# A change to a kernel

A Trainium2 kernel in raw Bass. Each change is traced through the code before it is run; then its result is given, and at the end why.

## The inputs

From the reference program:

~~~python
kernel_name = 'mk_dlrm_tower_d1_rec_r8_39d510'
~~~

The reference program's inputs, by name, type and shape:

~~~text
r_dense_features: float32 [512, 128]
ids: int32 [512, 26]
tbl_0: float32 [1250, 128]
tbl_1: float32 [1000, 128]
tbl_2: float32 [1000, 128]
tbl_3: float32 [125000, 128]
tbl_4: float32 [1250, 128]
tbl_5: float32 [12500, 128]
tbl_6: float32 [1250, 128]
tbl_7: float32 [12500, 128]
tbl_8: float32 [1250, 128]
tbl_9: float32 [1250, 128]
tbl_10: float32 [1250, 128]
tbl_11: float32 [1250, 128]
tbl_12: float32 [1000, 128]
tbl_13: float32 [1000, 128]
tbl_14: float32 [1000, 128]
tbl_15: float32 [12500, 128]
tbl_16: float32 [1250, 128]
tbl_17: float32 [1250, 128]
tbl_18: float32 [1000, 128]
tbl_19: float32 [1000, 128]
tbl_20: float32 [1250, 128]
tbl_21: float32 [12500, 128]
tbl_22: float32 [12500, 128]
tbl_23: float32 [12500, 128]
tbl_24: float32 [1000, 128]
tbl_25: float32 [1000, 128]
W_top1: float32 [607, 512]
b_top1: float32 [512]
W_top2: float32 [512, 256]
b_top2: float32 [256]
W_top3: float32 [256, 1]
~~~

## The kernel

This version passes the check below.

~~~python
from contextlib import ExitStack
import concourse.bass as bass
from concourse import mybir
F32 = mybir.dt.float32
F32R = mybir.dt.float32r
I32 = mybir.dt.int32
U32 = mybir.dt.uint32
ALU = mybir.AluOpType
ACT = mybir.ActivationFunctionType
def bass_dlrm_tower(nc, ids, dense, tables, small_ids, small_tables, w1_pairs, w1_dense, w2, params, out):
    P = 128
    B, D = dense.shape
    NT = len(tables)
    NL = len(small_tables)
    F = NT + NL + 1
    TILES = B // P
    SLOT = 32
    NS = P // SLOT
    NQ = P // NS
    HALF = (F - 1) // 2
    KP = w1_pairs.shape[0]
    NKP = w1_pairs.shape[1]
    H1 = w1_pairs.shape[2]
    H2 = w2.shape[2]
    J1, J2 = H1 // P, H2 // P
    GF = 4
    groups = [list(range(a, min(a + GF, NT))) for a in range(0, NT, GF)]
    NG = len(groups)
    QC = 8
    NCH = NQ // QC
    QB = 4
    KR = 125
    LK = [tbl.shape[0] // KR for tbl in small_tables]
    LKMAX = max(LK)
    RAW, OH = 3, 8
    WARM = 14
    assert LK[0] - 1 <= OH
    assert all(k * KR == tbl.shape[0] for k, tbl in zip(LK, small_tables))
    def onehots_before(i):
        return sum(k - 1 for k in LK[:i])
    with ExitStack() as ctx:
        def sb(name, shape, dt=F32):
            return ctx.enter_context(nc.sbuf_tensor(name, shape, dt))
        def psum(name, shape):
            return ctx.enter_context(nc.psum_tensor(name, shape, F32))
        def sem(name):
            return ctx.enter_context(nc.semaphore(name))
        ids_sb = sb("ids_sb", [P, TILES, NT], I32)
        x_sb = sb("x_sb", [P, TILES, D])
        rows = sb("rows", [P, 2, NT, D])
        small_ids_sb = sb("small_ids_sb", [P, RAW, B], I32)
        table_sb = sb("table_sb", [P, RAW, LKMAX, D])
        table_hi = sb("table_hi", [P, 2, LKMAX, D], F32R)
        table_lo = sb("table_lo", [P, 2, LKMAX, D], F32R)
        onehot = sb("onehot", [P, OH, B], F32R)
        distance = sb("distance", [P, B])
        onehot_act = sb("onehot_act", [P, 2, B], F32R)
        neg_row_no = sb("neg_row_no", [P, len(set(LK)), LKMAX])
        one = sb("one", [P, 1])
        row_no_i = sb("row_no_i", [P, len(set(LK)), LKMAX], I32)
        row_no = sb("row_no", [P, len(set(LK)), LKMAX])
        ident = sb("ident", [P, P])
        featT = sb("featT", [P, TILES, NQ, NS, SLOT])
        xT = sb("xT", [P, TILES, P])
        gram = sb("gram", [P, 2, NQ, F])
        gramT = sb("gramT", [P, 2, F + HALF, SLOT])
        pairs = sb("pairs", [P, 2, F, HALF])
        pairsT = sb("pairsT", [P, 2, NKP, P])
        w1p_sb = sb("w1p_sb", [P, NKP, H1])
        w1d_sb = sb("w1d_sb", [P, 2, H1])
        w1x = sb("w1x", [P, H1])
        w2_sb = sb("w2_sb", [P, J1, H2])
        par_sb = sb("par_sb", [P, J1 + J2 + J2])
        h1T = sb("h1T", [P, 2, J1, P])
        h2T = sb("h2T", [P, 2, J2, P])
        y_sb = sb("y_sb", [1, P, TILES])
        tr_ps = psum("tr_ps", [P, 2, GF, P])
        gram_ps = psum("gram_ps", [P, 2, 2, 512])
        mlp_ps = psum("mlp_ps", [P, 2, 512])
        ids_in, x_in, w1p_in, w1d_in, w2_in, par_in = map(sem, (
            "ids_in", "x_in", "w1p_in", "w1d_in", "w2_in", "par_in"))
        rows_in = [[sem(f"rows_in_{t}_{g}") for g in range(NG)] for t in range(TILES)]
        ident_zero, ident_ready, pad_zero = sem("ident_zero"), sem("ident_ready"), sem("pad_zero")
        w1x_ready = sem("w1x_ready")
        table_in = [sem(f"table_in_{i}") for i in range(NL)]
        small_ids_in = [sem(f"small_ids_in_{i}") for i in range(NL)]
        iota_done, row_no_ready = sem("iota_done"), sem("row_no_ready")
        hi_ready, lo_ready, onehot_made = sem("hi_ready"), sem("lo_ready"), sem("onehot_made")
        one_ready, distance_made, act_onehot_made = sem("one_ready"), sem("distance_made"), sem("act_onehot_made")
        onehot_used, lookup_stored = sem("onehot_used"), sem("lookup_stored")
        tr_done = sem("tr_done")
        tr_stored = sem("tr_stored")
        gram_done = sem("gram_done")
        diag_act, diag_dve = sem("diag_act"), sem("diag_dve")
        gramT_ready, pairs_ready = sem("gramT_ready"), sem("pairs_ready")
        pairsT_done, pairsT_ready = sem("pairsT_done"), sem("pairsT_ready")
        h1_done, h1_ready = sem("h1_done"), sem("h1_ready")
        h2_done, h2_ready = sem("h2_done"), sem("h2_ready")
        y_done, y_ready, y_out = sem("y_done"), sem("y_ready"), sem("y_out")
        LAST = TILES - 1
        def h1_block(t, j):
            if t == LAST:
                return (tr_ps[:, 0, 0, :], tr_ps[:, 1, 0, :], gram_ps[:, 0, 0, 0:P], gram_ps[:, 0, 1, 0:P])[j]
            return mlp_ps[:, j % 2, (j // 2) * P:(j // 2 + 1) * P]
        def pairs_block(t, c):
            if t == LAST:
                return (mlp_ps[0:KP, 1, 0:P], gram_ps[0:KP, 1, 0, 0:P], gram_ps[0:KP, 1, 1, 0:P])[c]
            return mlp_ps[0:KP, 1, c * P:(c + 1) * P]
        def turn(t, g):
            return 1 + t * NG + g
        slot_ends = {LAST - 2: (NG - 2, NG - 2, NG, NG), LAST - 1: (1, NG - 2, NG - 1, NG)}
        def turns_in(t, slot):
            ends = (0,) + slot_ends.get(t, (NG, NG, NG, NG))
            return [g for g in range(ends[slot], ends[slot + 1]) if t < LAST and turn(t + 1, g) > NL]
        block = ctx.enter_context(nc.Block())
        @block.sync
        def _(sp):
            def small_table(i):
                if i >= RAW:
                    sp.wait_ge(lo_ready, i - RAW + 1)
                    sp.wait_ge(onehot_made, onehots_before(i - RAW + 1))
                    sp.wait_ge(act_onehot_made, i - RAW + 1)
                every = bass.AP(small_ids.tensor, small_ids[i:i + 1, :].offset, [[0, P], [1, B]])
                sp.dma_start(small_ids_sb[:, i % RAW, :], every).then_inc(small_ids_in[i], 16)
                src = small_tables[i].rearrange("(p k) d -> p k d", p=KR)
                for part in (slice(0, KR // 16 * 16), slice(KR // 16 * 16, KR)):
                    sp.dma_start(table_sb[part, i % RAW, 0:LK[i], :], src[part]).then_inc(table_in[i], 16)
            sp.dma_start(ids_sb[:, :, :], ids.rearrange("(p t) f -> p t f", t=TILES)).then_inc(ids_in, 16)
            small_table(0)
            small_table(1)
            sp.dma_start(x_sb[:, :, :], dense.rearrange("(p t) d -> p t d", t=TILES)).then_inc(x_in, 16)
            for i in range(2, NL):
                small_table(i)
            sp.dma_start(par_sb[:, :], params).then_inc(par_in, 16)
            sp.dma_start(w1d_sb[:, :, :], w1_dense).then_inc(w1d_in, 16)
            sp.dma_start(w1p_sb[0:KP, :, :], w1_pairs).then_inc(w1p_in, 16)
            sp.dma_start(w2_sb[:, :, :], w2).then_inc(w2_in, 16)
            sp.wait_ge(y_ready, TILES)
            sp.dma_start(out.rearrange("(a p t) o -> a p (t o)", a=1, t=TILES), y_sb[:, :, :]).then_inc(y_out, 16)
            sp.wait_ge(y_out, 16)
        @block.gpsimd
        def _(pool):
            nc.gpsimd.memset(ident[:, :], 0.0).then_inc(ident_zero, 1)
            pool.wait_ge(ident_zero, 1)
            nc.gpsimd.affine_select(out=ident[:, :], in_=ident[:, :], compare_op=ALU.not_equal, fill=1.0,
                                    base=0, pattern=[[-1, P]], channel_multiplier=1).then_inc(ident_ready, 1)
            for m, n in enumerate(sorted(set(LK))):
                last = nc.gpsimd.iota(row_no_i[:, m, :], pattern=[[1, LKMAX]], base=0, channel_multiplier=n)
            last.then_inc(iota_done, 1)
            pool.wait_ge(ids_in, 16)
            for t in range(TILES):
                for g, fs in enumerate(groups):
                    if t >= 2:
                        pool.wait_ge(tr_done, turn(t - 2, g) + 1)
                    for f in fs:
                        pool.indirect_dma_start(
                            out=rows[:, t % 2, f, :], out_offset=None, in_=tables[f][:, :],
                            in_offset=bass.IndirectOffsetOnAxis(ap=ids_sb[:, t, f:f + 1].bitcast(U32), axis=0),
                        ).then_inc(rows_in[t][g], 16)
        def store_features(copy, t, g, n):
            fs = groups[g]
            src = tr_ps[:, n % 2, 0:len(fs), :].rearrange("d f (s q) -> d f s q", s=NS)
            dst = featT[:, t, :, :, 1 + fs[0]:2 + fs[-1]].rearrange("d q s f -> d f s q")
            return copy(dst, src)
        def store_diagonal(copy, t, c, s):
            src = gram_ps[SLOT * s:SLOT * (s + 1), (t * NCH + c) % 2, :, 0:QB * NS * F]
            src = src.rearrange("p b (q r g) -> p b q r g", q=QB, r=NS)[:, :, :, s, :]
            dst = gram[SLOT * s:SLOT * (s + 1), t % 2, c * QC:(c + 1) * QC, :]
            return copy(dst.rearrange("p (b q) g -> p b q g", q=QB), src)
        @block.scalar
        def _(act):
            def features(t, g):
                n = turn(t, g)
                act.wait_ge(tr_done, n + 1)
                store_features(nc.scalar.copy, t, g, n).then_inc(tr_stored, 1)
            def diagonals(t, c):
                act.wait_ge(gram_done, t * NCH + c + 1)
                if c == 0 and t >= 2:
                    act.wait_ge(gramT_ready, 2 * (t - 1))
                for s in (0, 1):
                    last = store_diagonal(nc.scalar.copy, t, c, s)
                last.then_inc(diag_act, 1)
            def hidden1(t):
                if t >= 2:
                    act.wait_ge(h2_done, J2 * (t - 1))
                for j in range(J1):
                    act.wait_ge(h1_done, t * J1 + j + 1)
                    nc.scalar.activation(h1T[:, t % 2, j, :], h1_block(t, j), ACT.Relu,
                                         bias=par_sb[:, j:j + 1]).then_inc(h1_ready, 1)
            def hidden2(t):
                if t >= 2:
                    act.wait_ge(y_done, t - 1)
                for j in range(J2):
                    act.wait_ge(h2_done, t * J2 + j + 1)
                    nc.scalar.activation(h2T[:, t % 2, j, :], mlp_ps[:, j, 0:P], ACT.Relu,
                                         bias=par_sb[:, J1 + j:J1 + j + 1]).then_inc(h2_ready, 1)
            def result(t):
                act.wait_ge(y_done, t + 1)
                nc.scalar.copy(y_sb[0:1, :, t], mlp_ps[0:1, 0, 0:P]).then_inc(y_ready, 1)
            def high_part(i):
                act.wait_ge(table_in[i], 32)
                if i >= 2:
                    act.wait_ge(onehot_used, onehots_before(i - 1))
                half = LK[i] // 2
                for ks in (slice(0, half), slice(half, LK[i])):
                    nc.scalar.copy(table_hi[0:KR, i % 2, ks, :],
                                   table_sb[0:KR, i % RAW, ks, :]).then_inc(hi_ready, 1)
            def last_onehot(i):
                act.wait_ge(small_ids_in[i], 16)
                k, kind = LK[i] - 1, sorted(set(LK)).index(LK[i])
                if i == 0:
                    act.wait_ge(row_no_ready, 2)
                    act.wait_ge(one_ready, 1)
                else:
                    act.wait_ge(act_onehot_made, i)
                nc.scalar.activation(distance[0:KR, :], small_ids_sb[0:KR, i % RAW, :], ACT.Abs,
                                     bias=neg_row_no[0:KR, kind, k:k + 1]).then_inc(distance_made, 1)
                act.wait_ge(distance_made, i + 1)
                nc.scalar.activation(onehot_act[0:KR, i % 2, :], distance[0:KR, :], ACT.Relu, scale=-1.0,
                                     bias=one[0:KR, :]).then_inc(act_onehot_made, 1)
            def store_lookup(i):
                act.wait_ge(onehot_used, onehots_before(i + 1))
                dst = featT[:, :, :, :, 1 + NT + i].rearrange("d t q s -> d t s q")
                src = gram_ps[:, i % 2, 0, :].rearrange("d (t s q) -> d t s q", t=TILES, s=NS)
                nc.scalar.copy(dst, src).then_inc(lookup_stored, 1)
            high_part(0)
            last_onehot(0)
            for i in range(NL):
                if i + 1 < NL:
                    high_part(i + 1)
                    last_onehot(i + 1)
                store_lookup(i)
                if i == 0:
                    act.wait_ge(tr_done, 1)
                    nc.scalar.copy(featT[:, :, :, :, 0].rearrange("d t q s -> d t s q"),
                                   tr_ps[:, 0, :, :].rearrange("d t (s q) -> d t s q", s=NS))
                    nc.scalar.copy(xT[:, :, :], tr_ps[:, 0, :, :]).then_inc(tr_stored, 1)
                if i > 0:
                    features((i - 1) // NG, (i - 1) % NG)
            features((NL - 1) // NG, (NL - 1) % NG)
            for g in range(NG):
                if turn(0, g) > NL:
                    features(0, g)
            act.wait_ge(par_in, 16)
            for t in range(TILES):
                for c in range(NCH - 1):
                    diagonals(t, c)
                if 1 <= t < LAST:
                    hidden1(t - 1)
                for g in turns_in(t, 0):
                    features(t + 1, g)
                diagonals(t, NCH - 1)
                for g in turns_in(t, 1):
                    features(t + 1, g)
                if t >= 1:
                    hidden2(t - 1)
                for g in turns_in(t, 2):
                    features(t + 1, g)
                if t >= 1:
                    result(t - 1)
                for g in turns_in(t, 3):
                    features(t + 1, g)
                if t == LAST - 1:
                    hidden1(t)
            hidden1(LAST)
            hidden2(LAST)
            result(LAST)
        @block.vector
        def _(dve):
            def diagonals(t, c):
                dve.wait_ge(gram_done, t * NCH + c + 1)
                for s in (2, 3):
                    last = store_diagonal(nc.vector.tensor_copy, t, c, s)
                last.then_inc(diag_dve, 1)
            def arrange_pairs(t):
                dve.wait_ge(diag_dve, NCH * (t + 1))
                dve.wait_ge(diag_act, NCH * (t + 1))
                src = gram[:, t % 2, :, :].rearrange("p q g -> p g q")
                nc.vector.transpose(gramT[:, t % 2, 0:F, :], src).then_inc(gramT_ready, 1)
                dve.wait_ge(gramT_ready, 2 * t + 1)
                if t >= 2:
                    dve.wait_ge(pairsT_done, NKP * (t - 1))
                flat = gramT[:, t % 2, :, :].rearrange("p g f -> p (g f)")
                FC = F // NKP
                for c in range(NKP):
                    if c > 0:
                        dve.wait_ge(gramT_ready, 2 * t + 2)
                    diag = bass.AP(flat.tensor, flat.offset + SLOT + c * FC * (SLOT + 1),
                                   [list(flat.ap[0]), [SLOT + 1, FC], [SLOT, HALF]])
                    nc.vector.tensor_copy(pairs[:, t % 2, c * FC:(c + 1) * FC, :], diag).then_inc(pairs_ready, 1)
                    if c == 0:
                        nc.vector.transpose(gramT[:, t % 2, F:F + HALF, :], src[:, 0:HALF, :]).then_inc(gramT_ready, 1)
            def pairs_turned(t):
                if t >= 2:
                    dve.wait_ge(h1_done, J1 * (t - 1))
                for c in range(NKP):
                    dve.wait_ge(pairsT_done, NKP * t + (c + 1 if t == LAST else NKP))
                    nc.vector.tensor_copy(pairsT[0:KP, t % 2, c, :], pairs_block(t, c)).then_inc(pairsT_ready, 1)
            def low_part(i):
                dve.wait_ge(hi_ready, 2 * (i + 1))
                if i >= 2:
                    dve.wait_ge(onehot_used, onehots_before(i - 1))
                nc.vector.tensor_tensor(table_lo[0:KR, i % 2, 0:LK[i], :], table_sb[0:KR, i % RAW, 0:LK[i], :],
                                        table_hi[0:KR, i % 2, 0:LK[i], :].bitcast(F32),
                                        ALU.subtract).then_inc(lo_ready, 1)
            def onehots(i):
                dve.wait_ge(small_ids_in[i], 16)
                kind = sorted(set(LK)).index(LK[i])
                for k in range(LK[i] - 1):
                    n = onehots_before(i) + k
                    if n >= OH:
                        dve.wait_ge(onehot_used, n - OH + 1)
                    nc.vector.tensor_scalar(onehot[0:KR, n % OH, :], small_ids_sb[0:KR, i % RAW, :],
                                            row_no[0:KR, kind, k:k + 1], None,
                                            ALU.is_equal).then_inc(onehot_made, 1)
            nc.vector.memset(one[:, :], 1.0).then_inc(one_ready, 1)
            nc.vector.memset(featT[:, :, :, :, F:SLOT], 0.0).then_inc(pad_zero, 1)
            dve.wait_ge(iota_done, 1)
            nc.vector.tensor_copy(row_no[:, :, :], row_no_i[:, :, :]).then_inc(row_no_ready, 1)
            nc.vector.tensor_scalar(neg_row_no[:, :, :], row_no_i[:, :, :], -1.0, None,
                                    ALU.mult).then_inc(row_no_ready, 1)
            dve.wait_ge(row_no_ready, 1)
            onehots(0)
            low_part(0)
            for i in range(1, NL):
                low_part(i)
                onehots(i)
            dve.wait_ge(w1d_in, 16)
            nc.vector.tensor_tensor(w1x[:, :], w1d_sb[:, 0, :], w1d_sb[:, 1, :], ALU.add).then_inc(w1x_ready, 1)
            for t in range(TILES):
                for c in range(NCH):
                    diagonals(t, c)
                    if 1 <= t < LAST and c == 1:
                        pairs_turned(t - 1)
                arrange_pairs(t)
                if t >= LAST - 1:
                    pairs_turned(t)
        @block.tensor
        def _(pe):
            def turn_features(t, g):
                n = turn(t, g)
                pe.wait_ge(rows_in[t][g], 16 * len(groups[g]))
                if n >= 2:
                    pe.wait_ge(tr_stored, n - 1)
                for i, f in enumerate(groups[g]):
                    last = nc.tensor.transpose(tr_ps[:, n % 2, i, :], rows[:, t % 2, f, :], ident[:, :])
                last.then_inc(tr_done, 1)
            def gram_chunk(t, c):
                m = t * NCH + c
                if m >= 2:
                    pe.wait_ge(diag_act, m - 1)
                    pe.wait_ge(diag_dve, m - 1)
                for i in range(QC):
                    q = c * QC + i
                    four = featT[:, t, q, :, :]
                    dst = gram_ps[:, m % 2, i // QB, (i % QB) * NS * F:(i % QB + 1) * NS * F]
                    last = nc.tensor.matmul(dst.rearrange("p (s f) -> p s f", s=NS),
                                            four.rearrange("d s f -> d (s f)"), four[:, :, 0:F],
                                            start=True, stop=True)
                last.then_inc(gram_done, 1)
            def turn_pairs(t):
                if t >= 1:
                    pe.wait_ge(h2_ready, J2 * t)
                flat = pairs[:, t % 2, :, :].rearrange("p f k -> p (f k)")
                for c in range(NKP):
                    pe.wait_ge(pairs_ready, NKP * t + c + 1)
                    nc.tensor.transpose(pairs_block(t, c), flat[:, c * KP:(c + 1) * KP],
                                        ident[:, :]).then_inc(pairsT_done, 1)
            def layer1_dense(t, j):
                nc.tensor.matmul(h1_block(t, j), w1x[:, j * P:(j + 1) * P], xT[:, t, :], start=True, stop=False)
            def layer1_pairs(t, j, c):
                last = nc.tensor.matmul(h1_block(t, j), w1p_sb[0:KP, c, j * P:(j + 1) * P],
                                        pairsT[0:KP, t % 2, c, :], start=False, stop=(c == NKP - 1))
                if c == NKP - 1:
                    last.then_inc(h1_done, 1)
            def layer1(t):
                pe.wait_ge(pairsT_ready, NKP * (t + 1))
                if t >= 1:
                    pe.wait_ge(y_ready, t)
                for j in range(J1):
                    if j >= 2:
                        pe.wait_ge(h1_ready, t * J1 + j - 1)
                    layer1_dense(t, j)
                    for c in range(NKP):
                        layer1_pairs(t, j, c)
            def layer1_last(t):
                for c in range(NKP):
                    pe.wait_ge(pairsT_ready, NKP * t + c + 1)
                    for j in range(J1):
                        layer1_pairs(t, j, c)
            def layer2_product(t, j, c):
                last = nc.tensor.matmul(mlp_ps[:, j, 0:P], w2_sb[:, c, j * P:(j + 1) * P],
                                        h1T[:, t % 2, c, :], start=(c == 0), stop=(c == J1 - 1))
                if c == J1 - 1:
                    last.then_inc(h2_done, 1)
            def layer2(t):
                for j in range(J2):
                    pe.wait_ge(h1_ready, t * J1 + J1 - 1 + j)
                    for c in range(J1):
                        if j == 0 and c == J1 - 1:
                            pe.wait_ge(h1_ready, (t + 1) * J1)
                        layer2_product(t, j, c)
            def layer2_last(t):
                pe.wait_ge(y_ready, t)
                for c in range(J1):
                    pe.wait_ge(h1_ready, t * J1 + c + 1)
                    for j in range(J2):
                        layer2_product(t, j, c)
            def layer3(t):
                for c in range(J2):
                    pe.wait_ge(h2_ready, t * J2 + c + 1)
                    last = nc.tensor.matmul(mlp_ps[0:1, 0, 0:P], par_sb[:, J1 + J2 + c:J1 + J2 + c + 1],
                                            h2T[:, t % 2, c, :], start=(c == 0), stop=(c == J2 - 1))
                last.then_inc(y_done, 1)
            def lookup(i):
                if i >= 2:
                    pe.wait_ge(lookup_stored, i - 1)
                pe.wait_ge(hi_ready, 2 * i + 1 if i == 0 else 2 * (i + 1))
                bank = gram_ps[:, i % 2, 0, :]
                last_k = LK[i] - 1
                def product(part, k, rows_of_k, start=False, stop=False):
                    return nc.tensor.matmul(bank, part[0:KR, i % 2, k, :], rows_of_k[0:KR], start=start, stop=stop)
                def made_by_dve(k):
                    n = onehots_before(i) + k
                    pe.wait_ge(onehot_made, n + 1)
                    return onehot[:, n % OH, :]
                def made_by_act():
                    pe.wait_ge(act_onehot_made, i + 1)
                    return onehot_act[:, i % 2, :]
                if i == 0:
                    for k in range(last_k):
                        if k == LK[0] // 2:
                            pe.wait_ge(hi_ready, 2)
                        product(table_hi, k, made_by_dve(k), start=(k == 0))
                    product(table_hi, last_k, made_by_act())
                    pe.wait_ge(lo_ready, 1)
                    product(table_lo, last_k, made_by_act())
                else:
                    product(table_hi, last_k, made_by_act(), start=True)
                    pe.wait_ge(lo_ready, i + 1)
                    product(table_lo, last_k, made_by_act())
                for k in range(last_k):
                    if i > 0:
                        product(table_hi, k, made_by_dve(k))
                    product(table_lo, k, made_by_dve(k), stop=(k == last_k - 1)).then_inc(onehot_used, 1)
            pe.wait_ge(ident_ready, 1)
            for i in range(WARM):
                nc.tensor.matmul(gram_ps[:, 1, 1, 0:P], ident[:, :], ident[:, :], start=True, stop=True)
            for i in range(NL):
                lookup(i)
                if i == 0:
                    pe.wait_ge(x_in, 16)
                    for t in range(TILES):
                        last = nc.tensor.transpose(tr_ps[:, 0, t, :], x_sb[:, t, :], ident[:, :])
                    last.then_inc(tr_done, 1)
                if i > 0:
                    turn_features((i - 1) // NG, (i - 1) % NG)
            turn_features((NL - 1) // NG, (NL - 1) % NG)
            for g in range(NG):
                if turn(0, g) > NL:
                    turn_features(0, g)
            pe.wait_ge(pad_zero, 1)
            pe.wait_ge(lookup_stored, NL)
            pe.wait_ge(w1x_ready, 1)
            pe.wait_ge(w1p_in, 16)
            pe.wait_ge(w2_in, 16)
            pe.wait_ge(par_in, 16)
            for t in range(TILES):
                pe.wait_ge(tr_stored, turn(t, NG - 1) + 1)
                gram_chunk(t, 0)
                gram_chunk(t, 1)
                if 1 <= t < LAST:
                    turn_pairs(t - 1)
                for c in range(2, NCH - 1):
                    gram_chunk(t, c)
                if 1 <= t < LAST:
                    layer1(t - 1)
                for g in turns_in(t, 0):
                    turn_features(t + 1, g)
                gram_chunk(t, NCH - 1)
                for g in turns_in(t, 1):
                    turn_features(t + 1, g)
                if t >= 1:
                    layer2(t - 1)
                for g in turns_in(t, 2):
                    turn_features(t + 1, g)
                if t == LAST:
                    pe.wait_ge(diag_act, NCH * TILES - 1)
                    pe.wait_ge(diag_dve, NCH * TILES - 1)
                    for j in range(J1):
                        layer1_dense(LAST, j)
                    turn_pairs(LAST)
                if t >= 1:
                    layer3(t - 1)
                if t == LAST - 1:
                    turn_pairs(t)
                for g in turns_in(t, 3):
                    turn_features(t + 1, g)
                if t == LAST - 1:
                    layer1(t)
            layer1_last(LAST)
            layer2_last(LAST)
            layer3(LAST)
def kernel(**inputs):
    import numpy as np
    import concourse.bacc as bacc
    from concourse.bass_utils import run_bass_kernel_spmd
    P = 128
    NT = 26
    SMALL = 8
    F = NT + 1
    HALF = (F - 1) // 2
    D = inputs["r_dense_features"].shape[1]
    w1 = np.asarray(inputs["W_top1"])
    H1 = w1.shape[1]
    H2 = inputs["W_top2"].shape[1]
    by_size = sorted(range(NT), key=lambda f: inputs[f"tbl_{f}"].shape[0])
    small, large = sorted(by_size[:SMALL]), sorted(by_size[SMALL:])
    slots = [0] + [1 + f for f in large + small]
    place = np.zeros((F, F), np.int64)
    iu, ju = np.triu_indices(F, k=1)
    place[iu, ju] = place[ju, iu] = D + np.arange(len(iu))
    order = np.array([place[slots[f], slots[(f + k) % F]] for f in range(F) for k in range(1, HALF + 1)])
    KP = F * HALF // 3
    w1_pairs = w1[order].reshape(3, KP, H1).transpose(1, 0, 2)
    w1_dense = np.stack([w1[0:D], w1[D + len(iu):]], axis=1)
    w2 = np.asarray(inputs["W_top2"]).reshape(-1, P, H2).transpose(1, 0, 2)
    params = np.concatenate([np.asarray(inputs[k]).reshape(-1, P).T for k in ("b_top1", "b_top2", "W_top3")], axis=1)
    ids = np.asarray(inputs["ids"])
    B = ids.shape[0]
    small_ids = ids[:, small].reshape(P, B // P, SMALL).transpose(2, 1, 0).reshape(SMALL, B)
    data = {"ids": ids[:, large], "small_ids": small_ids, "dense": inputs["r_dense_features"], "w1_pairs": w1_pairs,
            "w1_dense": w1_dense, "w2": w2, "params": params}
    data.update({f"tbl_{i}": inputs[f"tbl_{i}"] for i in range(NT)})
    nc = bacc.Bacc("TRN2", target_bir_lowering=False, num_devices=1)
    arrays, aps = {}, {}
    for name, a in data.items():
        a = np.ascontiguousarray(a)
        arrays[f"in_{name}"] = a
        aps[name] = nc.dram_tensor(f"in_{name}", a.shape, mybir.dt.from_np(a.dtype), kind="ExternalInput").ap()
    out = nc.dram_tensor("out_y", (B, 1), F32, kind="ExternalOutput").ap()
    bass_dlrm_tower(nc, aps["ids"], aps["dense"], [aps[f"tbl_{i}"] for i in large],
                    aps["small_ids"], [aps[f"tbl_{i}"] for i in small], aps["w1_pairs"], aps["w1_dense"], aps["w2"], aps["params"], out)
    r = run_bass_kernel_spmd(nc, [arrays], core_ids=[0])
    return r.results[0]["out_y"]
~~~

## The check

Each version is built for the chip and then run in the instruction-level simulator with its race detector on. The run must end, and the outputs must be finite and agree with the reference within bounds. A version can fail by a data race, a semaphore race, a deadlock, NaN or inf, wrong values, a read of memory that it has not written, or a refusal by the build. The simulator fills memory that was never written with NaN and refuses most reads of bytes that still belong to an earlier tile.

## Change 1, to the kernel above

~~~diff
--- before.py
+++ after.py
@@ -62,9 +62,7 @@
         ident = sb("ident", [P, P])
         featT = sb("featT", [P, TILES, NQ, NS, SLOT])
         xT = sb("xT", [P, TILES, P])
-        gram = sb("gram", [P, 2, NQ, F])
         gramT = sb("gramT", [P, 2, F + HALF, SLOT])
-        pairs = sb("pairs", [P, 2, F, HALF])
         pairsT = sb("pairsT", [P, 2, NKP, P])
         w1p_sb = sb("w1p_sb", [P, NKP, H1])
         w1d_sb = sb("w1d_sb", [P, 2, H1])
@@ -75,7 +73,7 @@
         h2T = sb("h2T", [P, 2, J2, P])
         y_sb = sb("y_sb", [1, P, TILES])
         tr_ps = psum("tr_ps", [P, 2, GF, P])
-        gram_ps = psum("gram_ps", [P, 2, 2, 512])
+        gram_ps = psum("gram_ps", [P, 2, NQ, SLOT])
         mlp_ps = psum("mlp_ps", [P, 2, 512])
         ids_in, x_in, w1p_in, w1d_in, w2_in, par_in = map(sem, (
             "ids_in", "x_in", "w1p_in", "w1d_in", "w2_in", "par_in"))
@@ -91,20 +89,23 @@
         tr_done = sem("tr_done")
         tr_stored = sem("tr_stored")
         gram_done = sem("gram_done")
-        diag_act, diag_dve = sem("diag_act"), sem("diag_dve")
-        gramT_ready, pairs_ready = sem("gramT_ready"), sem("pairs_ready")
+        gramT_ready = sem("gramT_ready")
+        rows_zero = sem("rows_zero")
         pairsT_done, pairsT_ready = sem("pairsT_done"), sem("pairsT_ready")
         h1_done, h1_ready = sem("h1_done"), sem("h1_ready")
         h2_done, h2_ready = sem("h2_done"), sem("h2_ready")
         y_done, y_ready, y_out = sem("y_done"), sem("y_ready"), sem("y_out")
         LAST = TILES - 1
+        def bank(n):
+            half = slice(n % 2 * (NQ // 2), (n % 2 + 1) * (NQ // 2))
+            return gram_ps[:, n // 2, half, :].rearrange("p q f -> p (q f)")
         def h1_block(t, j):
             if t == LAST:
-                return (tr_ps[:, 0, 0, :], tr_ps[:, 1, 0, :], gram_ps[:, 0, 0, 0:P], gram_ps[:, 0, 1, 0:P])[j]
+                return (tr_ps[:, 0, 0, :], tr_ps[:, 1, 0, :], bank(0)[:, 0:P], bank(1)[:, 0:P])[j]
             return mlp_ps[:, j % 2, (j // 2) * P:(j // 2 + 1) * P]
         def pairs_block(t, c):
             if t == LAST:
-                return (mlp_ps[0:KP, 1, 0:P], gram_ps[0:KP, 1, 0, 0:P], gram_ps[0:KP, 1, 1, 0:P])[c]
+                return (mlp_ps[0:KP, 1, 0:P], mlp_ps[0:KP, 1, P:2 * P], mlp_ps[0:KP, 1, 2 * P:3 * P])[c]
             return mlp_ps[0:KP, 1, c * P:(c + 1) * P]
         def turn(t, g):
             return 1 + t * NG + g
@@ -162,24 +163,12 @@
             src = tr_ps[:, n % 2, 0:len(fs), :].rearrange("d f (s q) -> d f s q", s=NS)
             dst = featT[:, t, :, :, 1 + fs[0]:2 + fs[-1]].rearrange("d q s f -> d f s q")
             return copy(dst, src)
-        def store_diagonal(copy, t, c, s):
-            src = gram_ps[SLOT * s:SLOT * (s + 1), (t * NCH + c) % 2, :, 0:QB * NS * F]
-            src = src.rearrange("p b (q r g) -> p b q r g", q=QB, r=NS)[:, :, :, s, :]
-            dst = gram[SLOT * s:SLOT * (s + 1), t % 2, c * QC:(c + 1) * QC, :]
-            return copy(dst.rearrange("p (b q) g -> p b q g", q=QB), src)
         @block.scalar
         def _(act):
             def features(t, g):
                 n = turn(t, g)
                 act.wait_ge(tr_done, n + 1)
                 store_features(nc.scalar.copy, t, g, n).then_inc(tr_stored, 1)
-            def diagonals(t, c):
-                act.wait_ge(gram_done, t * NCH + c + 1)
-                if c == 0 and t >= 2:
-                    act.wait_ge(gramT_ready, 2 * (t - 1))
-                for s in (0, 1):
-                    last = store_diagonal(nc.scalar.copy, t, c, s)
-                last.then_inc(diag_act, 1)
             def hidden1(t):
                 if t >= 2:
                     act.wait_ge(h2_done, J2 * (t - 1))
@@ -221,7 +210,7 @@
             def store_lookup(i):
                 act.wait_ge(onehot_used, onehots_before(i + 1))
                 dst = featT[:, :, :, :, 1 + NT + i].rearrange("d t q s -> d t s q")
-                src = gram_ps[:, i % 2, 0, :].rearrange("d (t s q) -> d t s q", t=TILES, s=NS)
+                src = bank(2 * (i % 2)).rearrange("d (t s q) -> d t s q", t=TILES, s=NS)
                 nc.scalar.copy(dst, src).then_inc(lookup_stored, 1)
             high_part(0)
             last_onehot(0)
@@ -243,13 +232,10 @@
                     features(0, g)
             act.wait_ge(par_in, 16)
             for t in range(TILES):
-                for c in range(NCH - 1):
-                    diagonals(t, c)
                 if 1 <= t < LAST:
                     hidden1(t - 1)
                 for g in turns_in(t, 0):
                     features(t + 1, g)
-                diagonals(t, NCH - 1)
                 for g in turns_in(t, 1):
                     features(t + 1, g)
                 if t >= 1:
@@ -267,29 +253,13 @@
             result(LAST)
         @block.vector
         def _(dve):
-            def diagonals(t, c):
-                dve.wait_ge(gram_done, t * NCH + c + 1)
-                for s in (2, 3):
-                    last = store_diagonal(nc.vector.tensor_copy, t, c, s)
-                last.then_inc(diag_dve, 1)
             def arrange_pairs(t):
-                dve.wait_ge(diag_dve, NCH * (t + 1))
-                dve.wait_ge(diag_act, NCH * (t + 1))
-                src = gram[:, t % 2, :, :].rearrange("p q g -> p g q")
-                nc.vector.transpose(gramT[:, t % 2, 0:F, :], src).then_inc(gramT_ready, 1)
-                dve.wait_ge(gramT_ready, 2 * t + 1)
+                dve.wait_ge(gram_done, NCH * (t + 1))
                 if t >= 2:
                     dve.wait_ge(pairsT_done, NKP * (t - 1))
-                flat = gramT[:, t % 2, :, :].rearrange("p g f -> p (g f)")
-                FC = F // NKP
-                for c in range(NKP):
-                    if c > 0:
-                        dve.wait_ge(gramT_ready, 2 * t + 2)
-                    diag = bass.AP(flat.tensor, flat.offset + SLOT + c * FC * (SLOT + 1),
-                                   [list(flat.ap[0]), [SLOT + 1, FC], [SLOT, HALF]])
-                    nc.vector.tensor_copy(pairs[:, t % 2, c * FC:(c + 1) * FC, :], diag).then_inc(pairs_ready, 1)
-                    if c == 0:
-                        nc.vector.transpose(gramT[:, t % 2, F:F + HALF, :], src[:, 0:HALF, :]).then_inc(gramT_ready, 1)
+                src = gram_ps[:, t % 2, :, :].rearrange("p q g -> p g q")
+                nc.vector.transpose(gramT[:, t % 2, 0:F, :], src[:, 0:F, :]).then_inc(gramT_ready, 1)
+                nc.vector.transpose(gramT[:, t % 2, F:F + HALF, :], src[:, 0:HALF, :]).then_inc(gramT_ready, 1)
             def pairs_turned(t):
                 if t >= 2:
                     dve.wait_ge(h1_done, J1 * (t - 1))
@@ -328,10 +298,8 @@
             dve.wait_ge(w1d_in, 16)
             nc.vector.tensor_tensor(w1x[:, :], w1d_sb[:, 0, :], w1d_sb[:, 1, :], ALU.add).then_inc(w1x_ready, 1)
             for t in range(TILES):
-                for c in range(NCH):
-                    diagonals(t, c)
-                    if 1 <= t < LAST and c == 1:
-                        pairs_turned(t - 1)
+                if 1 <= t < LAST:
+                    pairs_turned(t - 1)
                 arrange_pairs(t)
                 if t >= LAST - 1:
                     pairs_turned(t)
@@ -346,26 +314,25 @@
                     last = nc.tensor.transpose(tr_ps[:, n % 2, i, :], rows[:, t % 2, f, :], ident[:, :])
                 last.then_inc(tr_done, 1)
             def gram_chunk(t, c):
-                m = t * NCH + c
-                if m >= 2:
-                    pe.wait_ge(diag_act, m - 1)
-                    pe.wait_ge(diag_dve, m - 1)
+                if t >= 2 and c == 0:
+                    pe.wait_ge(gramT_ready, 2 * (t - 1))
                 for i in range(QC):
                     q = c * QC + i
-                    four = featT[:, t, q, :, :]
-                    dst = gram_ps[:, m % 2, i // QB, (i % QB) * NS * F:(i % QB + 1) * NS * F]
-                    last = nc.tensor.matmul(dst.rearrange("p (s f) -> p s f", s=NS),
-                                            four.rearrange("d s f -> d (s f)"), four[:, :, 0:F],
-                                            start=True, stop=True)
+                    for j in range(NS):
+                        one_sample = featT[:, t, q, j, 0:F]
+                        last = nc.tensor.matmul(gram_ps[SLOT * j:SLOT * j + F, t % 2, q, 0:F], one_sample, one_sample,
+                                                start=True, stop=True)
                 last.then_inc(gram_done, 1)
             def turn_pairs(t):
                 if t >= 1:
                     pe.wait_ge(h2_ready, J2 * t)
-                flat = pairs[:, t % 2, :, :].rearrange("p f k -> p (f k)")
+                flat = gramT[:, t % 2, :, :].rearrange("p g f -> p (g f)")
+                FC = F // NKP
                 for c in range(NKP):
-                    pe.wait_ge(pairs_ready, NKP * t + c + 1)
-                    nc.tensor.transpose(pairs_block(t, c), flat[:, c * KP:(c + 1) * KP],
-                                        ident[:, :]).then_inc(pairsT_done, 1)
+                    pe.wait_ge(gramT_ready, 2 * t + (2 if c > 0 else 1))
+                    diag = bass.AP(flat.tensor, flat.offset + SLOT + c * FC * (SLOT + 1),
+                                   [list(flat.ap[0]), [SLOT + 1, FC], [SLOT, HALF]])
+                    nc.tensor.transpose(pairs_block(t, c), diag, ident[:, :]).then_inc(pairsT_done, 1)
             def layer1_dense(t, j):
                 nc.tensor.matmul(h1_block(t, j), w1x[:, j * P:(j + 1) * P], xT[:, t, :], start=True, stop=False)
             def layer1_pairs(t, j, c):
@@ -416,10 +383,10 @@
                 if i >= 2:
                     pe.wait_ge(lookup_stored, i - 1)
                 pe.wait_ge(hi_ready, 2 * i + 1 if i == 0 else 2 * (i + 1))
-                bank = gram_ps[:, i % 2, 0, :]
+                out = bank(2 * (i % 2))
                 last_k = LK[i] - 1
                 def product(part, k, rows_of_k, start=False, stop=False):
-                    return nc.tensor.matmul(bank, part[0:KR, i % 2, k, :], rows_of_k[0:KR], start=start, stop=stop)
+                    return nc.tensor.matmul(out, part[0:KR, i % 2, k, :], rows_of_k[0:KR], start=start, stop=stop)
                 def made_by_dve(k):
                     n = onehots_before(i) + k
                     pe.wait_ge(onehot_made, n + 1)
@@ -445,7 +412,7 @@
                     product(table_lo, k, made_by_dve(k), stop=(k == last_k - 1)).then_inc(onehot_used, 1)
             pe.wait_ge(ident_ready, 1)
             for i in range(WARM):
-                nc.tensor.matmul(gram_ps[:, 1, 1, 0:P], ident[:, :], ident[:, :], start=True, stop=True)
+                nc.tensor.matmul(bank(3)[:, 0:P], ident[:, :], ident[:, :], start=True, stop=True)
             for i in range(NL):
                 lookup(i)
                 if i == 0:
@@ -485,8 +452,7 @@
                 for g in turns_in(t, 2):
                     turn_features(t + 1, g)
                 if t == LAST:
-                    pe.wait_ge(diag_act, NCH * TILES - 1)
-                    pe.wait_ge(diag_dve, NCH * TILES - 1)
+                    pe.wait_ge(gramT_ready, 2 * LAST)
                     for j in range(J1):
                         layer1_dense(LAST, j)
                     turn_pairs(LAST)
~~~

### Trace

1. Hunks in order.
- `gram` and `pairs` (SBUF) are removed.
- `gram_ps` becomes `[P, 2, NQ, SLOT]`.
- `diag_act`, `diag_dve` and `pairs_ready` go, and `rows_zero` is declared.
- `bank(n)` is added. At `LAST`, `h1_block` uses `bank(0)` and `bank(1)`, and `pairs_block` uses three column ranges of `mlp_ps` bank 1.
- `store_diagonal` and both `diagonals` go, with their calls.
- `store_lookup`, `lookup` and the warm-up use `bank(...)`.
- `arrange_pairs` transposes directly from `gram_ps`.
- `pairs_turned(t-1)` leaves the removed loop of `diagonals` and still comes ahead of `arrange_pairs(t)`.
- `gram_chunk` does one matmul per sample and waits on `gramT_ready`.
- `turn_pairs` reads a diagonal pattern of `gramT`.
- The wait before the last dense products becomes `gramT_ready` at `2 * LAST`.

2. Sizes. `tr_ps[:, 0, t, :]` stores to `xT[:, TILES, P]` and the lookup bank of 512 splits as (t s q), so TILES=4, NS=4, NQ=32, NCH=4. F=27, HALF=13, NKP=3, KP=117, FC=9, NT=18, NG=5, NL=8, LAST=3. `gram_ps` holds 2·32·32·4 = 8192 bytes, four banks as before. With two each for `tr_ps` and `mlp_ps` that makes 8 banks. SBUF shrinks. `bank(0)` is half 0 with q 0–15, `bank(1)` half 0 with q 16–31, and `bank(2)` and `bank(3)` are half 1. Each is exactly 512 fp32.

3. Is the new matmul legal? Output `gram_ps[SLOT*j:SLOT*j+F, t%2, q, 0:F]` starts at partition 0, 32, 64 or 96, with M=27, N=27, K=128. The Trainium skill's TensorE page takes the column tile from the output's start partition, and these four are the allowed ones. `start=True` clears written-bits of the bank in that quadrant, but each product is a single matmul and clearing leaves data alone. No sum is lost.

4. Who writes everything that the transpose reads? The read is `src = gram_ps[:, t % 2, :, :]` over all 128 partitions, then `src[:, 0:F, :]`, so columns 0–26 of every q. The gram products write only partitions 0–26, 32–58, 64–90 and 96–122. The old product had the stationary operand `four.rearrange("d s f -> d (s f)")`, 128 columns wide, whose padding came from the memset of `featT[..., F:SLOT]`, so it filled partitions 27–31 of each slot with zeros. The new one does not.

5. Could earlier writes cover the rows 27–31? Lookups write `bank(2 * (i % 2))`, thus `bank(0)` and `bank(2)`, all partitions and 512 columns. The warm-up writes `bank(3)[:, 0:P]`, which is q 16–19 of half 1. Nothing writes `bank(1)` before t=0. `h1_block` reaches `bank(1)` only at `LAST`. `rows_zero` would be the natural name for a clearing step, but no line increments or waits on it, and no memset names `gram_ps`.

6. First trip, t=0. `dve.wait_ge(gram_done, 4)` passes after 32·4 products. The first transpose then reads half 0, q 16–31, partitions 27–31, 59–63, 91–95 and 123–127. Those PSUM bytes have never been written and hold NaN. The value would land at `gramT[32s+q, 0, g, f]` with f = 27–31. At t=1 the same occurs in `bank(3)` for q 20–31. No schedule avoids it.

7. Does that NaN reach the output? `diag` starts at `SLOT + c*FC*33` with steps 33 and 32, giving element 32(1+f+k)+f with f ≤ 26. The last is c=2, f=26, k=12: 1274, i.e. g=39, f=26, inside 40·32=1280. Columns f ≥ 27 are never picked. The output therefore stays free of NaN from this; the offence is the read of unwritten memory itself.

8. Is the index arithmetic of chunk 0 satisfied by one transpose? c=0 reaches f=8, k=12, g=21, below 27, so `gramT_ready` at 2t+1 suffices. c=1 reaches f=17, g=30, needing the second transpose, and waits for 2t+2. Ordered. The 3-D stationary pattern has 9·13 = 117 elements per partition with partitions from dim 0; whether the builder wants a 2-D shape there the printed lines do not show.

9. Slot reuse. `gram_chunk(2,0)` waits `gramT_ready >= 2`, so both transposes of t=0 are complete before half 0 is overwritten; t=3 waits for 4. `gramT` half 0 at t=2 waits `pairsT_done >= 3`, all of `turn_pairs(0)`. At `LAST`, `gramT_ready >= 6` covers the transposes of t=2 before `layer1_dense` takes `bank(0)` and `bank(1)`. These hold.

10. Deadlock? At t=1 the PE does chunks 0 and 1, `turn_pairs(0)`, chunk 2, `layer1(0)` needing `pairsT_ready >= 3`. VectorE at t=1 runs `pairs_turned(0)` first, needing only `pairsT_done >= 3`, then waits for `gram_done >= 8`. At t=2 the same with `h2_ready >= 2`, already produced by `hidden2(0)`. `turn_pairs(2)` needs `gramT_ready` 5 and 6, from `arrange_pairs(2)`, whose four chunks come earlier on the PE. ScalarE loses only its diagonals and keeps the PE's order of features. No cycle.

11. Last trip, `pairs_block(3, c)`. All three blocks are now in `mlp_ps` bank 1: columns 0–127, 128–255, 256–383. `pairs_turned(3)` still waits per chunk: `NKP * t + (c + 1 if t == LAST else NKP)`, so at `pairsT_done >= 10` VectorE may read chunk 0. The PE goes on with chunks 1 and 2 after `gramT_ready >= 8`, with no wait on `pairsT_ready` between. The old code placed the three in different banks.

12. Does anything separate them? After the second transpose VectorE proceeds to the copy of chunk 0, and the same increment releases the PE's write of chunk 1. The PSUM page says a TensorE write and a VectorE read on one bank and quadrant collide even at disjoint columns. So an unordered bank conflict exists, but at t=3, long after the read in step 6.

13. The remaining accesses at `LAST`: `turn_pairs(3)` waits `h2_ready >= 6`, so `hidden2(2)` has left bank 1; `layer2_last` follows `h1_ready`, which follows every `pairsT` copy. These are ordered.

14. Weighing. Two faults stand. The transpose at t=0 reads rows of `gram_ps` that no instruction wrote, on every schedule, and comes first. The bank conflict in `mlp_ps` bank 1 comes only in the last tile. The forecast is a failure on the unwritten PSUM rows; a NaN report at the same transpose would be the nearest alternative label, the bank conflict the next.

Verdict before the run: it reads memory that it has not written, or goes out of bounds (chance of passing: 6 in 100).

### Result

The version was refused by the build.

~~~text
AssertionError: matmul: the stationary operand (lhsT) lowers to [[2560, 128], [33, 9], [32, 13]], which must be a [K, M] pattern with exactly one free dimension (got 3 dims including the partition dim); slice or rearrange lhsT so its free dims merge (the compiler back end: "RHS AP can only have one free dimension")
  line 508, in kernel: bass_dlrm_tower(nc, aps["ids"], aps["dense"], [aps[f"tbl_{i}"] for i in large],
  line 306, in bass_dlrm_tower: @block.tensor
  line 440, in _: turn_pairs(t - 1)
  line 335, in turn_pairs: nc.tensor.transpose(pairs_block(t, c), diag, ident[:, :]).then_inc(pairsT_done, 1)
~~~

## Trying a fix

The message says that the stationary operand of `nc.tensor.transpose` in `turn_pairs` may have one free dimension. The change removed `pairs` and passed `diag` directly: row step 2·40·32 = 2560 over 128 partitions, then `[33, 9]` and `[32, 13]`. Since 13·32 is not 33, those dimensions cannot merge. A contiguous 117-element operand is needed, so VectorE again packs `diag` into `pairs`, counted by `pairs_ready`; the direct PSUM transposes stay. Two further faults, found in steps 4 to 6 and 11 to 12, are mended too. `one_sample` of width F leaves rows 27–31 unwritten, so the stationary operand takes all 32 zero-padded columns. The last pair blocks share one bank between PE writes and VectorE reads, so they return to separate banks, free once both transposes finish.

~~~diff
--- before.py
+++ after.py
@@ -64,4 +64,5 @@
         xT = sb("xT", [P, TILES, P])
         gramT = sb("gramT", [P, 2, F + HALF, SLOT])
+        pairs = sb("pairs", [P, 2, F, HALF])
         pairsT = sb("pairsT", [P, 2, NKP, P])
         w1p_sb = sb("w1p_sb", [P, NKP, H1])
@@ -91,5 +92,5 @@
         gram_done = sem("gram_done")
         gramT_ready = sem("gramT_ready")
-        rows_zero = sem("rows_zero")
+        pairs_ready = sem("pairs_ready")
         pairsT_done, pairsT_ready = sem("pairsT_done"), sem("pairsT_ready")
         h1_done, h1_ready = sem("h1_done"), sem("h1_ready")
@@ -106,5 +107,5 @@
         def pairs_block(t, c):
             if t == LAST:
-                return (mlp_ps[0:KP, 1, 0:P], mlp_ps[0:KP, 1, P:2 * P], mlp_ps[0:KP, 1, 2 * P:3 * P])[c]
+                return (mlp_ps[0:KP, 1, 0:P], bank(2)[0:KP, 0:P], bank(3)[0:KP, 0:P])[c]
             return mlp_ps[0:KP, 1, c * P:(c + 1) * P]
         def turn(t, g):
@@ -261,4 +262,11 @@
                 nc.vector.transpose(gramT[:, t % 2, 0:F, :], src[:, 0:F, :]).then_inc(gramT_ready, 1)
                 nc.vector.transpose(gramT[:, t % 2, F:F + HALF, :], src[:, 0:HALF, :]).then_inc(gramT_ready, 1)
+                dve.wait_ge(gramT_ready, 2 * t + 2)
+                flat = gramT[:, t % 2, :, :].rearrange("p g f -> p (g f)")
+                FC = F // NKP
+                for c in range(NKP):
+                    diag = bass.AP(flat.tensor, flat.offset + SLOT + c * FC * (SLOT + 1),
+                                   [list(flat.ap[0]), [SLOT + 1, FC], [SLOT, HALF]])
+                    nc.vector.tensor_copy(pairs[:, t % 2, c * FC:(c + 1) * FC, :], diag).then_inc(pairs_ready, 1)
             def pairs_turned(t):
                 if t >= 2:
@@ -320,18 +328,16 @@
                     q = c * QC + i
                     for j in range(NS):
-                        one_sample = featT[:, t, q, j, 0:F]
-                        last = nc.tensor.matmul(gram_ps[SLOT * j:SLOT * j + F, t % 2, q, 0:F], one_sample, one_sample,
-                                                start=True, stop=True)
+                        one_sample = featT[:, t, q, j, :]
+                        last = nc.tensor.matmul(gram_ps[SLOT * j:SLOT * (j + 1), t % 2, q, 0:F], one_sample,
+                                                one_sample[:, 0:F], start=True, stop=True)
                 last.then_inc(gram_done, 1)
             def turn_pairs(t):
                 if t >= 1:
                     pe.wait_ge(h2_ready, J2 * t)
-                flat = gramT[:, t % 2, :, :].rearrange("p g f -> p (g f)")
-                FC = F // NKP
+                flat = pairs[:, t % 2, :, :].rearrange("p f k -> p (f k)")
                 for c in range(NKP):
-                    pe.wait_ge(gramT_ready, 2 * t + (2 if c > 0 else 1))
-                    diag = bass.AP(flat.tensor, flat.offset + SLOT + c * FC * (SLOT + 1),
-                                   [list(flat.ap[0]), [SLOT + 1, FC], [SLOT, HALF]])
-                    nc.tensor.transpose(pairs_block(t, c), diag, ident[:, :]).then_inc(pairsT_done, 1)
+                    pe.wait_ge(pairs_ready, NKP * t + c + 1)
+                    nc.tensor.transpose(pairs_block(t, c), flat[:, c * KP:(c + 1) * KP],
+                                        ident[:, :]).then_inc(pairsT_done, 1)
             def layer1_dense(t, j):
                 nc.tensor.matmul(h1_block(t, j), w1x[:, j * P:(j + 1) * P], xT[:, t, :], start=True, stop=False)
~~~

Each transpose now reads one contiguous run of 117 elements. The 32-column products write every PSUM row that VectorE transposes, with zeros from `pad_zero`. `pairs_ready` follows the wait for both transposes, so the last blocks in `bank(2)` and `bank(3)` start after their readers, and `pairsT_done` guards reuse of `pairs`. SBUF still holds less than the original. The remaining risk is an unseen limit on the direct PSUM transpose or on products in four column tiles. A pass is more likely than not. Chance of passing: 79 in 100.

The patched version passed the check.

The run confirms that the patched version builds and passes the check; it was not run on a chip. The patch cures the refusal. The try says that a contiguous operand is needed; the message asks only for one free dimension, and the dense copy is one way to get it. The patch gives up feeding the PE from `gramT` and the 27-column stationary operand. Its single wait for `2 * t + 2` also orders chunk 0's copy after the second transpose, which step 8 shows chunk 0 does not need. The zero-row and bank hunks were not tested alone.

## Why change 1 failed

The deciding rule comes from the build's message: without DoubleRow, as here, the free dims of a stationary operand have to merge into one. Two dims of more than one element merge only where the outer step equals the inner step times the inner count. Before the change, the copy into `pairs` protected the PE: VectorE read the strided pattern and wrote a dense one.

Two rules stand behind the other hunks, whose faults no run showed. Unwritten PSUM rows count as read even when their values are never picked. By the Trainium skill's PSUM page, a TensorE write and a VectorE read in one bank and quadrant have to be ordered, even at disjoint columns.

On a chip. The build refuses this version, so no program exists and nothing reaches a chip.

The trace in hindsight. Step 8 stopped at the exact place. It named a "3-D stationary pattern", then left its legality as something the printed lines do not show. Bounds and semaphore order were checked, but not whether the two free dims merge.

The original code gave a strong hint: `four.rearrange("d s f -> d (s f)")` flattens the stationary operand while the moving `four[:, :, 0:F]` keeps two free dims. The removed copy into `pairs` deserved a reason.

Step 14 ranked the read of unwritten rows first; a refusal by the build comes before any run.

That read is gone in the patched version, whose 32-column stationary operand carries the zeros of `pad_zero` into the rows that step 4 found missing. The conflict of step 12 is gone too, with the last tile's chunks 1 and 2 in `bank(2)` and `bank(3)`.

To carry over. When a change removes a gather copy and feeds the strided pattern to a PE transpose or, without DoubleRow, as a matmul's stationary operand, check that its free dims merge into one: among dims of more than one element and nonzero step, each outer step must equal the inner step times the inner count.
